# A change to a kernel

A Trainium2 kernel in raw Bass. Each change is traced through the code before it is run; then its result is given, and at the end why.

## The inputs

From the reference program:

~~~python
kernel_name = 'mk_gnn_resnorm_d1_gnn_r32_035ac2'
_drawn_inputs = setup_inputs
def setup_inputs(seed: int=0):
    np.random.seed(seed)
    _w = jnp.asarray
    def _rec_inputs():
        import jax
        import jax.numpy as jnp
        _gk = jax.random.key(seed)
        x = -0.000202 + 1 * jax.random.normal(jax.random.fold_in(_gk, 1), (50000, 128), jnp.float32)
        src = jax.random.randint(jax.random.fold_in(_gk, 2), (25000,), 0, 50000, jnp.int32)
        dst = jax.random.randint(jax.random.fold_in(_gk, 3), (25000,), 0, 50000, jnp.int32)
        _o = jnp.argsort(dst, stable=True)
        src = src[_o]
        dst = dst[_o]
        edge_weight = jax.random.uniform(jax.random.fold_in(_gk, 12), (25000,), jnp.float32, 0.0, 0.999998)
        return (x, src, dst, edge_weight)
    x, src, dst, edge_weight = _rec_inputs()
    def _L0_gnn_setup():
        import jax, jax.numpy as jnp
        import numpy as np
        N, E, H = (50000, 25000, 128)
        LN_EPS = 1e-05
        def layer_norm(x, gamma, beta):
            mu = jnp.mean(x, axis=-1, keepdims=True)
            var = jnp.mean((x - mu) ** 2, axis=-1, keepdims=True)
            return (x - mu) * jax.lax.rsqrt(var + LN_EPS) * gamma + beta
        key = jax.random.key(seed)
        ks = jax.random.split(key, 8)
        sc = 1.0 / np.sqrt(2 * H)
        return {'x': jax.random.normal(ks[0], (N, H), dtype=jnp.float32), 'edge_index': jax.random.randint(ks[1], (2, E), 0, N, dtype=jnp.int64), 'edge_weights': jax.random.uniform(ks[2], (E,), dtype=jnp.float32), 'msg_w': jax.random.normal(ks[3], (2 * H, H), dtype=jnp.float32) * sc, 'msg_b': jnp.zeros((H,), jnp.float32), 'msg_g': jnp.ones((H,), jnp.float32), 'msg_beta': jnp.zeros((H,), jnp.float32), 'upd_w': jax.random.normal(ks[4], (2 * H, H), dtype=jnp.float32) * sc, 'upd_b': jnp.zeros((H,), jnp.float32), 'upd_g': jnp.ones((H,), jnp.float32), 'upd_beta': jnp.zeros((H,), jnp.float32), 'gate_w': jax.random.normal(ks[5], (H, 1), dtype=jnp.float32) / np.sqrt(H), 'gate_b': jnp.zeros((1,), jnp.float32)}
    _L0_gnn_all = _L0_gnn_setup()
    _L0_gnn_in = {k: v for k, v in _L0_gnn_all.items() if k in ('msg_w', 'msg_b', 'msg_g', 'msg_beta', 'upd_w', 'upd_b', 'upd_g', 'upd_beta', 'gate_w', 'gate_b')}
    del _L0_gnn_all
    return {'x': x, 'src': src, 'dst': dst, 'edge_weight': edge_weight, 'L0_gnn_msg_w': _L0_gnn_in['msg_w'], 'L0_gnn_msg_b': _L0_gnn_in['msg_b'], 'L0_gnn_msg_g': _L0_gnn_in['msg_g'], 'L0_gnn_msg_beta': _L0_gnn_in['msg_beta'], 'L0_gnn_upd_w': _L0_gnn_in['upd_w'], 'L0_gnn_upd_b': _L0_gnn_in['upd_b'], 'L0_gnn_upd_g': _L0_gnn_in['upd_g'], 'L0_gnn_upd_beta': _L0_gnn_in['upd_beta'], 'L0_gnn_gate_w': _L0_gnn_in['gate_w'], 'L0_gnn_gate_b': _L0_gnn_in['gate_b']}
def setup_inputs(seed=0):
    import zlib
    import numpy as np
    out = dict(_drawn_inputs(seed))
    spreads = {'L0_gnn_msg_b': (0.0, 0.8),
     'L0_gnn_msg_g': (1.0, 0.6),
     'L0_gnn_msg_beta': (0.0, 0.8),
     'L0_gnn_upd_b': (0.0, 0.1),
     'L0_gnn_upd_g': (1.0, 0.2),
     'L0_gnn_upd_beta': (0.0, 0.298)}
    factors = {}
    for name, (base, spread) in spreads.items():
        noise = np.random.default_rng([zlib.crc32(name.encode()), seed]).standard_normal(out[name].shape)
        drawn = base * np.exp(spread * noise) if base else spread * noise
        out[name] = jnp.asarray(drawn.astype(out[name].dtype))
    for name, factor in factors.items():
        out[name] = (out[name] * factor).astype(out[name].dtype)
    return out
~~~

## The kernel

This version passes the check below. Parts that the changes do not touch are left out, as marked.

~~~python
from contextlib import ExitStack
import concourse.bass as bass
import numpy as np
from concourse import mybir
ALU = mybir.AluOpType
ACT = mybir.ActivationFunctionType
AX = mybir.AxisListType
F32 = mybir.dt.float32
I32 = mybir.dt.int32
BF16 = mybir.dt.bfloat16
P = 128
T = 4
LN_EPS = 1e-05
COUNT_EPS = 1e-08
REACH = 9
HALF = P // 2
SPAN = (T - 1) * HALF + P
FAR = float(1 << 20)
# ... lines 19 to 21 left out
HEAD = 2
SLOTS = 4
ROW = P + 1
def tiles(ap):
    return ap.rearrange("p (t h) -> p t h", h=P)
class Step:
    def __init__(self, c, m=None, unroll=1):
        self.c, self.m, self.unroll = c, m, unroll
    def back(self, n):
        return Step(self.c - n, self.m, self.unroll)
    def over(self, n):
        return Step(self.c // n, self.m, self.unroll // n if self.m is not None else 1)
    def at(self, a=1, b=0):
        return a * self.c + b if self.m is None else self.m * (a * self.unroll) + (a * self.c + b)
    def inside(self, low, high):
        return self.m is not None or low <= self.c < high
# ... lines 38 to 40 left out
def gnn_kernel(nc, x, src, dst, edge_weight, msg_w, msg_b, msg_g, msg_beta,
               upd_w, upd_b, upd_g, upd_beta, gate_w, gate_b, consts, out):
    N, H = x.shape
    E, = src.shape
    ET = -(-E // P)
# ... lines 46 to 49 left out
    NK = NB // 2
    assert NB == 2 * NK and NK == EG and EG % 2 == 1
    WT = NB * T
# ... lines 53 to 57 left out
    C_IDENT, C_IOTA, C_PLACE, C_BOUND, C_BOUNDC, C_TBASE, C_BASE, C_PART, C_LIMIT, C_WIN, C_END = const_columns(WT)
    with ExitStack() as ctx:
        def sb(name, shape, dt=F32):
            return ctx.enter_context(nc.sbuf_tensor(name, shape, dt))
        def psum(name):
            return ctx.enter_context(nc.psum_tensor(name, [P, 512], F32))
        def sem(name):
            return ctx.enter_context(nc.semaphore(name))
        rows_dram = nc.dram_tensor("rows_scratch", [MSG0 + NB * BN, ROW], F32, kind="Internal").ap()
        const_in = sb("const_in", [P, C_END])
        ident = const_in[:, C_IDENT:C_IDENT + P]
# ... lines 69 to 73 left out
        weights = sb("weights", [P, 4, P])
# ... lines 75 to 78 left out
        gate_bias = sb("gate_bias", [P, 1])
# ... lines 80 to 95 left out
        window = [sb(f"window{s}", [P, T * ROW]) for s in range(4)]
# ... lines 97 to 123 left out
        def sel_out(n):
            return (ps_h, ps_x, ps_t)[n // 3][:, n % 3 * ROW:(n % 3 + 1) * ROW]
        def u_tile(j, n):
            return ps_u[:, (j // 2) * 512 + (j % 2) * ROW:][:, 0:n]
        u_by_bank = ps_u[:].rearrange("p (a c) -> p a c", a=2)[:, :, 0:2 * ROW].rearrange(
            "p a (t h) -> p a t h", h=ROW)
        u_gates = u_by_bank[:, :, :, P:ROW]
        w_mean = sb("w_mean", [P, 4])
        bias_in = sb("bias_in", [P, 2, P])
        bias_mean = sb("bias_mean", [P, 2])
        upd_bias = sb("upd_bias", [P, P])
# ... lines 135 to 137 left out
        gate_b_in = sb("gate_b_in", [P, 1])
        halo_i = sb("halo_i", [P, 2, P + 2 * REACH], I32)
        halo = sb("halo", [P, 2, P + 2 * REACH])
        next_i = sb("next_i", [P, 2], I32)
        first_next = sb("first_next", [P, 2])
        first = sb("first", [P, 2])
        src_i = sb("src_i", [P, 2, P], I32)
        src_f = sb("src_f", [P, 2, P])
# ... lines 146 to 153 stand in the diff
        odd_sum = sb("odd_sum", [P, 1])
        sel = sb("sel", [P, 2, 2 * T * P])
        sel_rhs = sb("sel_rhs", [P, 2, ROW])
        fine = sb("fine", [P, 2 * T])
        fine_out = sb("fine_out", [P, 2 * T, P])
        starts = sb("starts", [P, 2 * T])
        ends = sb("ends", [P, T])
        block_start = sb("block_start", [P, 1])
# ... lines 162 to 172 stand in the diff
        block_starts_ready, starts_T, starts_ready = sem("block_starts_ready"), sem("starts_T"), sem("starts_ready")
        pads_stored = sem("pads_stored")
        met, weight_T, zeros_ready, sum_chain = sem("met"), sem("weight_T"), sem("zeros_ready"), sem("sum_chain")
        general_copied, slot_seen = sem("general_copied"), sem("slot_seen")
        general_gathered = [[sem(f"general_{side}{s}") for s in range(2)] for side in ("src", "dst")]
        group_loaded, group_hot, group_summed = sem("group_loaded"), sem("group_hot"), sem("group_summed")
        block_summed, sums_read, sums_ready, sums_stored = (
            sem("block_summed"), sem("sums_read"), sem("sums_ready"), sem("sums_stored"))
        walk_sems = []
        def walk_sem(name):
            walk_sems.append(sem(name))
            return walk_sems[-1]
        gathered = [[sem(f"gathered_{side}{s}") for s in range(SLOTS)] for side in ("src", "dst")]
# ... lines 186 to 206 left out
        def wait(eng, semaphore, value):
            if not (isinstance(value, int) and value <= 0):
                eng.wait_ge(semaphore, value)
        def walk(eng, step, last_lag, unroll=2):
            count = (NK - 1 - last_lag - 2) // unroll
# ... lines 212 to 214 left out
            with eng.Fori(0, count) as m:
                for c in range(start, start + unroll):
                    step(Step(c, m, unroll))
            for c in range(NK - 1, NK + last_lag):
                step(Step(c))
        def edge(task, at, lag):
            g = at.back(lag)
            if g.inside(HEAD, EG):
                task(g)
        def node(task, at, lag, b):
            k = at.back(lag)
            if k.inside(0, NK):
                task(k, b)
        def all_edges(eng, task):
            for g in range(3):
                task(Step(g))
            with eng.Fori(0, (EG - 3) // 2) as m:
                for c in range(3, 5):
                    task(Step(c, m, 2))
        def meet(eng, n):
            eng.drain().then_inc(met, 1)
            eng.wait_ge(met, 5 * n)
            eng.drain()
        def restart(eng, n):
            meet(eng, 2 * n - 1)
            if eng is nc.sync:
                for s in walk_sems:
                    eng.sem_clear(s)
            meet(eng, 2 * n)
# ... lines 244 to 267 stand in the diff
                             (next_i[full - 1:full, 1:2], row(dst, (ET - 1) * P, 1)),
                             (halo_i[1:P, 0, 0:REACH], before[0:P - 1]),
                             (halo_i[0:full, 1, 0:REACH], before[P - 1:]),
                             (halo_i[full:full + 1, 1, 0:REACH], row(dst, (ET - 1) * P - REACH, REACH)),
                             (halo_i[:, 0, REACH + P:], after[0:P]),
# ... lines 273 to 281 stand in the diff
            def block_rows(t, q, half=None):
                first_row = LAST if isinstance(q, int) and q == NB - 1 else q * BN
                if half is None:
                    return t[bass.ds(first_row, BN), :].rearrange("(j p) h -> p j h", p=P)
                return t[bass.ds(first_row + half * (BN // 2), BN // 2), :].rearrange("(j p) h -> p j h", p=P)
            def load_x(k, b):
                slot = 2 * (k.c % 2) + b
                wait(sp, y_ready, k.at(2, b - 3))
# ... lines 290 to 292 left out
            def pair_ready(k):
                wait(sp, u_done, k.at(4, -4))
# ... lines 295 to 297 left out
                else:
                    later = k.back(-1)
                    sp.wait_ge(rows_stored[later.c % 2], later.over(2).at(16, 16))
            def load_window(k, b, at):
                slot = 2 * (k.c % 2) + b
                for i in range(2):
                    sp.dma_start(window[slot][FIXED:P, :].rearrange("p (a i h) -> p i a h", i=2, h=ROW)[:, i],
                                 rows_dram[bass.ds(at + i * HALF, 2 * P), :].rearrange(
                                     "(a p) h -> p a h", p=P)[0:P - FIXED]).then_inc(win_loaded[slot], 16)
            def load_node_rows(k, b):
                slot = 2 * (k.c % 2) + b
                for i in range(2):
                    sp.dma_start(window[slot][:].rearrange("p (i a h) -> p i a h", i=2, h=ROW)[:, i],
# ... lines 311 to 317 left out
            def store_rows(g):
                sp.wait_ge(rows_ready, g.at(1, 1))
                sp.dma_start(rows_dram[bass.ds(g.at(BN, EDGE0), BN), :].rearrange("(j p) h -> p j h", p=P),
                             msg_rows[g.c % 2][:].rearrange("p (j h) -> p j h", h=ROW)).then_inc(
                                 rows_stored[g.c % 2], 16)
            def step(at, by_window=True):
                node(load_x, at, 2, 1)
                node(store_out, at, 4, 0)
                edge(store_rows, at, 0)
# ... lines 327 to 339 left out
            def sum_by_node():
# ... lines 341 to 345 left out
                with sp.Fori(0, NB) as q:
                    with sp.Fori(0, EG) as g:
                        sp.wait_ge(group_summed, q * EG + g + 1)
                        sp.dma_start(window[0][:].rearrange("p (j h) -> p j h", h=ROW),
                                     rows_dram[bass.ds(g * BN + EDGE0, BN), :].rearrange(
                                         "(j p) h -> p j h", p=P)).then_inc(group_loaded, 16)
                    sp.wait_ge(sums_ready, q + 1)
# ... lines 353 to 372 stand in the diff
                sp.wait_ge(rows_stored[s], 16 * ((EG + 1 - s) // 2))
        @block.gpsimd
        def _(pool):
            def gather_rows(rows, j, offsets):
                return nc.gpsimd.indirect_dma_start(rows[:, j * P:(j + 1) * P], None, x,
                                                    bass.IndirectOffsetOnAxis(ap=offsets, axis=0))
            def gather(g):
                s = g % SLOTS
                for side, read in enumerate((src_in, dst_in)):
                    wait(pool, read, g - SLOTS + 1)
                    for j in range(side * T, (side + 1) * T):
                        gather_rows(pair_rows[s], j, gather_idx[:, g, j:j + 1]).then_inc(gathered[side][s], 16)
            def gather_again(g):
                s = g.c % 2
                wait(pool, src_in, g.at(1, -1))
                wait(pool, dst_in, g.at(1, -1))
# ... lines 389 to 398 left out
            with is_general(pool):
                for side in range(2):
                    for s in range(SLOTS):
                        pool.wait_ge(gathered[side][s], 16 * T)
                restart(pool, 1)
                all_edges(pool, gather_again)
                restart(pool, 2)
            for g in range(SLOTS, EG):
                gather(g)
# ... lines 408 to 423 stand in the diff
                nc.scalar.copy(xsT[g.c % 2][:], ps_xs[:]).then_inc(xsT_ready, 1)
            def xdT_of(g):
                act.wait_ge(dst_in, g.at(1, 1))
                wait(act, z_done, g.at(1, -1))
                nc.scalar.copy(xdT[g.c % 2][:], ps_xd[:]).then_inc(xdT_ready, 1)
# ... lines 429 to 440 left out
            def emT_of(g):
                act.wait_ge(zn_back, g.at(1, 1))
                wait(act, mup_done, g.at(1, -1))
                nc.scalar.activation(emT[g.c % 2][:], ps_xs[:], ACT.Relu, bias=columns[:, 1:2],
                                     scale=columns[:, 0:1]).then_inc(emT_ready, 1)
            def xT_of(k, b):
                act.wait_ge(x_in, k.at(2, b + 1))
                wait(act, u_done, k.at(4, 2 * b - 2))
                nc.scalar.copy(xT[b][:], ps_x[:]).then_inc(xT_ready, 1)
# ... lines 450 to 460 left out
            def gates(k, b):
                act.wait_ge(u_done, k.at(4, 2 * b + 2))
                if k.m is None:
                    wait(act, gate_chain, k.at(4, 2 * b - 3))
                nc.scalar.activation(gate_exp[b][:].rearrange("p (a t) -> p a t", a=2).unsqueeze(3), u_gates,
                                     ACT.Exp, bias=gate_bias[:], scale=-1.0).then_inc(gate_exp_ready, 1)
# ... lines 467 to 473 left out
            def u_norm(k, b, a):
                if a == 0:
                    act.wait_ge(u_rstd_ready, k.at(2, b + 1))
                    wait(act, un_in, k.at(2, b - 1))
# ... lines 478 to 485 left out
            def hT_of(k, b):
                act.wait_ge(un_in, k.at(2, b + 1))
                wait(act, h_back, k.at(2, b - 1))
# ... lines 489 to 492 left out
                nc.scalar.activation(y_ln[b][:], y_small[b][:, 4], ACT.Ln, bias=LN_EPS / 4,
                                     scale=1.0 / P).then_inc(y_ln_ready, 1)
# ... lines 495 to 510 stand in the diff
                node(first_norms, at, 4, 1)
                node(other_norms, at, 4, 1)
# ... lines 513 to 533 left out
                edge(emT_of, at, 0)
                node(u_ln_of, at, 3, 1)
                node(gates, at, 3, 1)
# ... lines 537 to 549 stand in the diff
            def tile(t, j):
                return t[:, j * P:(j + 1) * P]
            def table_transposes(i, table, ps):
                pe.wait_ge(table_in, i + 1)
# ... lines 554 to 560 stand in the diff
            pe.wait_ge(sel_ready, 1)
            for n in range(2 * T):
                for c in range(2):
# ... lines 564 to 566 left out
            pe.wait_ge(params_ready, 1)
            def mean_weights():
                table_transposes(3, mean_weight, ps_u[:, 256:512])
            def general_and_starts():
# ... lines 571 to 573 left out
                nc.tensor.transpose(ps_t[0:1, 0:P], block_start[:], ident).then_inc(starts_T, 1)
            def bias(bank, rows):
                nc.tensor.matmul(bank, ones_bf[:], rows[:].rearrange("p t h -> p (t h)"),
                                 start=True, stop=False, skip_group_check=True)
            def pair_side(g, side, bank, rows, landed):
                s = g.c % len(rows)
                pe.wait_ge(landed[side][s], g.over(len(rows)).at(16 * T, 16 * T))
                for j in range(T):
                    last = nc.tensor.transpose(tile(bank, j), tile(rows[s], side * T + j), ident)
                return last
            def src_transposes(g, rows=pair_rows, landed=gathered):
                wait(pe, emT_ready, g.at())
                pair_side(g, 0, ps_xs, rows, landed).then_inc(src_in, 1)
            def dst_transposes(g, rows=pair_rows, landed=gathered):
                wait(pe, xdT_ready, g.at())
                pair_side(g, 1, ps_xd, rows, landed).then_inc(dst_in, 1)
            def message(g):
                pe.wait_ge(xsT_ready, g.at(1, 1))
                pe.wait_ge(xdT_ready, g.at(1, 1))
                wait(pe, rows_ready, g.at())
                bias(ps_z[:], msg_bias)
                for j in range(T):
                    nc.tensor.matmul(tile(ps_z, j), tile(xsT[g.c % 2], j), w_src, start=False, stop=False,
                                     skip_group_check=True)
                    last = nc.tensor.matmul(tile(ps_z, j), tile(xdT[g.c % 2], j), w_dst, start=False, stop=True,
                                            skip_group_check=True)
                last.then_inc(z_done, 1)
            def message_transposes(g):
                pe.wait_ge(zn_ready, g.at(1, 1))
                for j in range(T):
                    last = nc.tensor.transpose(tile(ps_xs, j), tile(zn[g.c % 2], j), ident)
                last.then_inc(zn_back, 1)
            def message_update(g):
                pe.wait_ge(emT_ready, g.at(1, 1))
                for j in range(T):
                    last = nc.tensor.matmul(tile(ps_z, j), tile(emT[g.c % 2], j), u_msg, start=True, stop=True)
                last.then_inc(mup_done, 1)
            def x_transposes(k, b):
                slot = 2 * (k.c % 2) + b
                pe.wait_ge(x_loaded[slot], k.over(2).at(16, 16))
                wait(pe, xT_ready, k.at(2, b))
# ... lines 615 to 617 left out
            def update(k, b, a):
# ... lines 619 to 622 left out
                wait(pe, un_ready, k.at(4, 2 * b - 1 + a))
# ... lines 624 to 634 left out
            def update_transposes(k, b):
                pe.wait_ge(un_ready, k.at(4, 2 * b + 2))
                wait(pe, hT_ready, k.at(2, b))
                for j in range(T):
                    last = nc.tensor.transpose(tile(ps_t, j), tile(un[b], j), ident)
                last.then_inc(un_in, 1)
            def back_transposes(k, b):
                pe.wait_ge(hT_ready, k.at(2, b + 1))
                wait(pe, y_ready, k.at(2, b))
                for j in range(T):
                    last = nc.tensor.transpose(tile(ps_h, j), tile(hT[b], j), ident)
                last.then_inc(h_back, 1)
            def general_edge(g):
                src_transposes(g, general_rows, general_gathered)
                dst_transposes(g, general_rows, general_gathered)
                message(g)
                message_transposes(g)
                message_update(g)
            def head(between=()):
                g = Step(0)
                src_transposes(g)
                dst_transposes(g)
                message(g)
                for task in between[0:1]:
                    task()
                message_transposes(g)
                message_update(g)
                dst_transposes(Step(1))
# ... lines 663 to 676 stand in the diff
                edge(message_update, at, 1)
                edge(src_transposes, at, 0)
                node(first_update, at, 3, 0)
# ... lines 680 to 682 left out
                edge(message, at, 0)
# ... lines 684 to 688 left out
                edge(message_transposes, at, 0)
            def sum_by_node():
                banks = (ps_t[:], xT[0][:]), (ps_x[:, 0:T], xT[0][:, 0:T])
                with pe.Fori(0, NB) as q:
# ... lines 693 to 695 left out
                    with pe.Fori(0, EG) as g:
                        pe.wait_ge(group_hot, q * EG + g + 1)
                        for i in range(T):
                            for j in range(T):
                                nc.tensor.matmul(tile(ps_t, j), tile(sum_hot[i], j),
                                                 window[0][:, i * ROW:i * ROW + P],
# ... lines 702 to 704 left out
                        last.then_inc(group_summed, 1)
                    for bank, zeros in banks:
                        last = nc.tensor.matmul(bank, ones[:], zeros, start=False, stop=True, skip_group_check=True)
# ... lines 708 to 713 stand in the diff
                last.then_inc(weight_T, 1)
                all_edges(pe, general_edge)
                pe.wait_ge(zeros_ready, 1)
# ... lines 717 to 722 stand in the diff
            links = [0]
            def link(instruction):
                links[0] += 1
# ... lines 726 to 741 stand in the diff
            for s in range(4):
                v.memset(window[s][0:1, :].rearrange("p (j h) -> p j h", h=ROW)[:, :, P:ROW], ALWAYS)
            dve.wait_ge(pads_ready, 4)
            dve.wait_ge(keys_loaded, 16 * 6)
            here = halo[:, :, REACH:REACH + P]
            v.tensor_copy(src_f[:], src_i[:]).then_inc(table_in, 1)
            link(v.tensor_copy(here, halo_i[:, :, REACH:REACH + P]))
            v.scalar_tensor_tensor(dst_idx_f[:], here, FAR, here, ALU.is_lt, ALU.mult).then_inc(table_in, 1)
            v.tensor_copy(first[:], halo[:, :, REACH:REACH + 1].rearrange("p c a -> p (c a)")).then_inc(table_in, 1)
            for i in range(2):
                dve.wait_ge(table_T, i + 1)
# ... lines 753 to 770 stand in the diff
            for i in range(3):
# ... lines 772 to 777 stand in the diff
                link(v.scalar_tensor_tensor(bias_sum[:, i], bias_part[:, i], mask[i], bias_sum[:, i - 1],
                                            ALU.mult, ALU.add))
            v.tensor_copy(msg_bias[:], bias_sum[:, 2].unsqueeze(1).to_broadcast([P, T, P])).then_inc(params_ready, 1)
            dve.wait_ge(edges_loaded, 16 * 12)
            v.tensor_copy(first_next[:], next_i[:])
            v.tensor_copy(sel_rhs[:, :, 0:P], here)
            v.tensor_copy(sel_rhs[:, :, P:ROW], const_in[:, C_TBASE:C_TBASE + 2].unsqueeze(2))
            link(v.memset(first[0:1, 0:1], -1.0))
            bound = const_in[:, C_BOUND:C_BOUND + 2 * T * P]
            for c in range(2):
                last = v.tensor_scalar(sel[:, c], bound, first_next[:, c:c + 1], None, ALU.is_le)
            link(last)
            for c in range(2):
                last = v.scalar_tensor_tensor(sel[:, c], bound, first[:, c:c + 1], sel[:, c], ALU.is_gt, ALU.mult)
# ... lines 792 to 816 stand in the diff
                v.tensor_tensor(odd[:, 0], here, halo[:, :, REACH + 1:REACH + 1 + P], ALU.is_gt)
                link(v.tensor_tensor(odd[:, 1], here, halo[:, :, 2 * REACH:2 * REACH + P], ALU.is_equal))
                v.memset(odd[:, 2], 0.0)
                link(v.scalar_tensor_tensor(odd[:, 1], here, FAR, odd[:, 1], ALU.is_lt, ALU.mult))
                dve.wait_ge(sel_done, 1)
                for n in range(2 * T):
                    last = v.tensor_scalar(fine_out[:, n], sel_out(n)[:, 0:P],
# ... lines 824 to 829 stand in the diff
                steps = const_in[:, C_WIN:C_WIN + T]
                v.tensor_tensor(ends[:], starts[:, T:2 * T], steps, ALU.subtract)
                link(v.tensor_tensor(starts[:, 0:T], starts[:, 0:T], steps, ALU.subtract))
                link(v.tensor_reduce(block_start[:], starts[:, 0:T], AX.X, ALU.min))
                link(v.tensor_scalar(ends[:], ends[:], float(P - FIXED), block_start[:], ALU.subtract, ALU.is_gt))
                v.tensor_copy(odd[0:NB, 2, 0, 0:T], ends[0:NB])
                link(v.tensor_tensor(odd[0:NB, 2, 1, 0:1], block_start[0:NB], const_in[0:NB, C_LIMIT:C_LIMIT + 1],
                                     ALU.is_gt))
                v.tensor_reduce(odd_sum[:], odd[:].rearrange("p a b c -> p (a b c)"), AX.X, ALU.add).then_inc(
                    odd_ready, 1)
                v.tensor_scalar(block_start[:], block_start[:], float(EDGE0), None, ALU.add).then_inc(
                    block_starts_ready, 1)
            def general_and_starts():
                dve.wait_ge(odd_done, 1)
                link(v.tensor_scalar(general[:], ps_u[:, 1023:1024], 1.0, None, ALU.min))
# ... lines 845 to 847 left out
            def by_row(column):
                return column.unsqueeze(2).to_broadcast([P, T, P])
            def z_norm(g):
                dve.wait_ge(z_rstd_ready, g.at(1, 1))
                wait(dve, zn_back, g.at(1, -1))
                v.tensor_tensor(tiles(zn[g.c % 2][:]), tiles(ps_z[:]), by_row(z_rstd[:]), ALU.mult).then_inc(
                    zn_ready, 1)
            def rows(g):
                dve.wait_ge(mup_done, g.at(1, 1))
                wait(dve, rows_stored[g.c % 2], g.over(2).at(16))
                r = msg_rows[g.c % 2][:].rearrange("p (j h) -> p j h", h=ROW)
                v.tensor_tensor(r[:, :, 0:P], tiles(ps_z[:]), by_row(weight_col[:, bass.ds(g.at(T), T)]), ALU.mult)
                v.tensor_copy(r[:, :, P:ROW], dst_col[:, bass.ds(g.at(T), T)].unsqueeze(2)).then_inc(rows_ready, 1)
            def one_hots(k, b):
                slot = 2 * (k.c % 2) + b
                dve.wait_ge(win_loaded[slot], k.over(2).at(32, 32))
                wait(dve, u_done, k.at(4, 2 * b - 2))
                w = window[slot][:].rearrange("p (j h) -> p j h", h=ROW)
                v.scalar_tensor_tensor(tiles(onehot[b][:]), w[:, :, P:ROW].to_broadcast([P, T, P]),
                                       block_base[:, bass.ds(k.at(2, b), 1)], tiles(iota_block),
                                       ALU.subtract, ALU.is_equal).then_inc(hot_ready, 1)
            def residual(k, b):
                gates = gate_small[b]
                dve.wait_ge(gate_chain, k.at(4, 2 * b + 2))
                v.scalar_tensor_tensor(gates[:, 2], gates[:, 1], 2.0, gates[:, 1], ALU.add, ALU.mult).then_inc(
# ... lines 873 to 884 left out
            def small_sums(y_block, gate_block):
                if gate_block is not None:
                    n, c = gate_block
                    dve.wait_ge(gate_exp_ready, n.at(2, c + 1))
                    v.tensor_scalar(gate_small[c][:, 0], gate_exp[c][:], 2.0, 1.0, ALU.mult, ALU.add).then_inc(
                        gate_chain, 1)
                if y_block is not None:
# ... lines 892 to 895 left out
                    v.scalar_tensor_tensor(small[:, 1], gate_small[b][:, 2], P * LN_EPS / 4, stats[:, :, 2],
                                           ALU.mult, ALU.add).then_inc(y_chain, 1)
# ... lines 898 to 900 left out
                if y_block is not None:
                    dve.wait_ge(y_chain, k.at(8, 4 * b + 3))
                    v.scalar_tensor_tensor(small[:, 2], small[:, 0], P / 4.0, small[:, 0], ALU.mult, ALU.mult)
                    v.tensor_tensor(small[:, 3], small[:, 1], stats[:, :, 5], ALU.add).then_inc(y_chain, 1)
                    v.scalar_tensor_tensor(small[:, 5], small[:, 0], -0.5, stats[:, :, 1],
                                           ALU.mult, ALU.add).then_inc(y_mean_ready, 1)
                    dve.wait_ge(y_chain, k.at(8, 4 * b + 4))
                    v.tensor_tensor(small[:, 4], small[:, 2], small[:, 3], ALU.add).then_inc(y_var_ready, 1)
# ... lines 909 to 913 left out
            def result(k, b):
                dve.wait_ge(y_rstd_ready, k.at(2, b + 1))
                dve.wait_ge(y_mean_ready, k.at(2, b + 1))
                wait(dve, out_stored[b], k.at(16))
                for j in range(T):
                    cols = slice(j * P, (j + 1) * P)
                    last = v.tensor_scalar(out_rows[b][:, cols], y[b][:, cols], y_small[b][:, 5, j:j + 1],
                                           y_rstd[b][:, j:j + 1], ALU.subtract, ALU.mult)
                last.then_inc(out_ready, 1)
            def whole_edge(g):
                z_norm(g)
                rows(g)
            def head(between=()):
                z_norm(Step(0))
# ... lines 928 to 937 stand in the diff
                node(result, at, 4, 0)
                node(y_halves, at, 4, 1)
                node(one_hots, at, 2, 0)
                edge(rows, at, 0)
# ... lines 942 to 947 left out
            def sum_by_node():
                v.memset(xT[0][:], 0.0).then_inc(zeros_ready, 1)
                for j in range(T):
                    last = v.tensor_scalar(iota_block[0:1, j * P:(j + 1) * P], iota_row[0:1, :], float(j * P), None,
                                           ALU.add)
                link(last)
                for j in range(T):
                    v.tensor_scalar(block_nodes[:, j * P:(j + 1) * P], iota_row, float(j * P), None, ALU.add)
                    last = v.tensor_scalar(node_col[:, j:j + 1], const_in[:, C_TBASE:C_TBASE + 1], 1.0 / P,
                                           float(j * P), ALU.mult, ALU.add)
                last.then_inc(sum_chain, 1)
                with dve.Fori(0, NB) as q:
                    with dve.Fori(0, EG) as g:
                        dve.wait_ge(sum_chain, 5 * q + 1)
                        dve.wait_ge(group_loaded, q * (16 * EG) + g * 16 + 16)
                        for i in range(T):
                            last = v.tensor_scalar(sum_hot[i][:], block_nodes[:],
                                                   window[0][:, i * ROW + P:(i + 1) * ROW], None, ALU.is_equal)
# ... lines 966 to 968 left out
                    v.tensor_scalar(node_recip[:, 0], ps_x[:, 0:T], COUNT_EPS, None, ALU.add).then_inc(sum_chain, 1)
# ... lines 970 to 972 left out
                    v.scalar_tensor_tensor(node_recip[:, 2], ps_x[:, 0:T], 0.0, node_recip[:, 1],
                                           ALU.is_gt, ALU.mult).then_inc(sum_chain, 1)
                    dve.wait_ge(sum_chain, 5 * q + 4)
                    r = msg_rows[0][:].rearrange("p (j h) -> p j h", h=ROW)
                    v.tensor_tensor(r[:, :, 0:P], tiles(ps_t[:]), by_row(node_recip[:, 2]), ALU.mult).then_inc(
                        sums_read, 1)
                    dve.wait_ge(sums_read, q + 2)
                    v.tensor_tensor(r[:, :, 0:P], r[:, :, 0:P], upd_bias[:].unsqueeze(1).to_broadcast([P, T, P]),
                                    ALU.add)
                    v.tensor_copy(r[:, :, P:ROW], node_col[:].unsqueeze(2)).then_inc(sums_ready, 1)
# ... lines 983 to 990 stand in the diff
                all_edges(dve, whole_edge)
# ... lines 992 to 997 stand in the diff
    wt = blocks * T
    at = const_columns(wt)
    c = np.zeros((P, at[-1]), np.float32)
    rows = np.arange(P, dtype=np.float32)
# ... lines 1002 to 1011 left out
    c[:, at[1]:at[2]] = rows[None, :]
# ... lines 1013 to 1015 left out
    c[:, at[5]] = rows * P
    c[:, at[5] + 1] = (rows + P) * P
# ... lines 1018 to 1022 left out
_INS = ["x", "src", "dst", "edge_weight", "L0_gnn_msg_w", "L0_gnn_msg_b", "L0_gnn_msg_g", "L0_gnn_msg_beta",
# ... lines 1024 to 1038 left out
~~~

## The check

Each version is built for the chip and then run in the instruction-level simulator with its race detector on. The run must end, and the outputs must be finite and agree with the reference within bounds. A version can fail by a data race, a semaphore race, a deadlock, NaN or inf, wrong values, a read of memory that it has not written, or a refusal by the build. The simulator fills memory that was never written with NaN and refuses most reads of bytes that still belong to an earlier tile. The race detector takes semaphore waits and drains, with what follows from them, as order. Queue order serves between TensorE's matmuls and transposes, except in the row-tile case below; on another engine it does not order a compute instruction's write after an earlier compute instruction's read, whatever the distance. It also counts as data races, when nothing orders them, two engines on one PSUM bank and 32-partition quadrant, reads included; two matmuls from different row tiles of one tiling mode into one bank and quadrant; and two Pool instructions in which different Q7 cores both read or both write the same 16 partitions, the cores being counted from each operand's start partition. A wait on an engine's compute instruction covers its earlier compute instructions. Most reads of SBUF or PSUM bytes last written under another tensor's name are refused, padding included.

## Change 1, to the kernel above

~~~diff
--- before.py
+++ after.py
@@ -146,8 +146,8 @@
         dst_idx_f = sb("dst_idx_f", [P, 2, P])
         weight_f = sb("weight_f", [P, 2, P])
         mean_weight = sb("mean_weight", [P, 2, P])
-        same = [sb(f"same{s}", [P, 2, P + REACH], BF16) for s in range(3)]
-        count_side = [sb(f"count_side{s}", [P, 2, P], BF16) for s in range(2)]
+        equal = sb("equal", [P, 2, P + 2 * REACH - 1])
+        count_side = [sb(f"count_side{s}", [P, 2, P + REACH - 1]) for s in range(2)]
         count = sb("count", [P, 2, P])
         recip = sb("recip", [P, 2, P])
         odd = sb("odd", [P, 3, 2, P])
@@ -162,11 +162,12 @@
         general = sb("general", [P, 1])
         general_i = sb("general_i", [P, 1], I32)
         pad_rows = sb("pad_rows", [P, ROW])
-        loaded, edges_loaded, consts_loaded = sem("loaded"), sem("edges_loaded"), sem("consts_loaded")
+        ident_loaded, tables_loaded, places_loaded = sem("ident_loaded"), sem("tables_loaded"), sem("places_loaded")
+        loaded, edges_loaded, weights_loaded = sem("loaded"), sem("edges_loaded"), sem("weights_loaded")
         pads_ready = sem("pads_ready")
         table_in, table_T = sem("table_in"), sem("table_T")
         keys_loaded = sem("keys_loaded")
-        setup_chain, count_chain = sem("setup_chain"), sem("count_chain")
+        setup_chain = sem("setup_chain")
         sel_ready, sel_done = sem("sel_ready"), sem("sel_done")
         odd_ready, odd_done = sem("odd_ready"), sem("odd_done")
         idx_ready, params_ready = sem("idx_ready"), sem("params_ready")
@@ -244,24 +245,25 @@
         def is_general(eng):
             eng.wait_ge(starts_ready, 1)
             return eng.If(eng.value_load(general_i[0:1, 0:1], min_val=0, max_val=1) > 0)
+        def row(v, a, n):
+            return v[a:a + n].rearrange("(a q) -> a q", a=1)
+        def spread(eng, v, buffer, semaphore):
+            full, over = ET - P - 1, E - (ET - 1) * P
+            v2 = v[0:(ET - 1) * P].rearrange("(t q) -> t q", q=P)
+            eng.dma_start(buffer[:, 0, :], v2[0:P]).then_inc(semaphore, 16)
+            eng.dma_start(buffer[0:full, 1, :], v2[P:]).then_inc(semaphore, 16)
+            eng.dma_start(buffer[full:full + 1, 1, 0:over], row(v, (ET - 1) * P, over)).then_inc(semaphore, 16)
         block = ctx.enter_context(nc.Block())
         @block.sync
         def _(sp):
-            full, over = ET - P - 1, E - (ET - 1) * P
+            full = ET - P - 1
             by_tile = dst[0:(ET - 1) * P].rearrange("(t q) -> t q", q=P)
             before = dst[P - REACH:P - REACH + (ET - 2) * P].rearrange("(t q) -> t q", q=P)[:, 0:REACH]
             after = dst[P:(ET - 1) * P].rearrange("(t q) -> t q", q=P)[:, 0:REACH]
-            def row(v, a, n):
-                return v[a:a + n].rearrange("(a q) -> a q", a=1)
-            def spread(v, buffer, semaphore):
-                v2 = v[0:(ET - 1) * P].rearrange("(t q) -> t q", q=P)
-                sp.dma_start(buffer[:, 0, :], v2[0:P]).then_inc(semaphore, 16)
-                sp.dma_start(buffer[0:full, 1, :], v2[P:]).then_inc(semaphore, 16)
-                sp.dma_start(buffer[full:full + 1, 1, 0:over], row(v, (ET - 1) * P, over)).then_inc(semaphore, 16)
-            sp.dma_start(const_in[:], consts).then_inc(consts_loaded, 16)
+            sp.dma_start(ident, consts[:, C_IDENT:C_IDENT + P]).then_inc(ident_loaded, 16)
+            sp.wait_ge(pads_ready, 1)
+            spread(sp, src, src_i, keys_loaded)
             sp.wait_ge(pads_ready, 4)
-            spread(src, src_i, keys_loaded)
-            spread(dst, halo_i[:, :, REACH:REACH + P], keys_loaded)
             with nc.allow_non_contiguous_dma(reason="a word for each tile"):
                 for a, b in ((next_i[:, 0:1], after[0:P, 0:1]),
                              (next_i[0:full - 1, 1:2], after[P:, 0:1]),
@@ -273,9 +275,10 @@
                              (halo_i[0:full - 1, 1, REACH + P:], after[P:]),
                              (halo_i[full - 1:full, 1, REACH + P:], row(dst, (ET - 1) * P, REACH))):
                     sp.dma_start(a, b).then_inc(edges_loaded, 16)
-            spread(edge_weight, weight_f, edges_loaded)
-            sp.wait_ge(params_ready, 1)
+            spread(sp, edge_weight, weight_f, edges_loaded)
+            sp.dma_start(const_in[:, C_IOTA:C_BOUND], consts[:, C_IOTA:C_BOUND]).then_inc(places_loaded, 16)
             pads = [*range(0, EDGE0, P), *range(PAD0, MSG0, P)]
+            sp.wait_ge(pads_ready, 5)
             for a in pads:
                 sp.dma_start(rows_dram[a:a + P, :], pad_rows[:]).then_inc(pads_stored, 16)
             sp.wait_ge(pads_stored, 16 * len(pads))
@@ -353,20 +356,20 @@
                     sp.dma_start(rows_dram[bass.ds(q * BN + MSG0, BN), :].rearrange("(j p) h -> p j h", p=P),
                                  msg_rows[0][:].rearrange("p (j h) -> p j h", h=ROW)).then_inc(sums_stored, 16)
                 sp.wait_ge(sums_stored, 16 * (NB + 1))
-            def head():
-                for g in range(HEAD):
-                    store_rows(Step(g))
-            head()
+            store_rows(Step(0))
             with is_general(sp):
+                store_rows(Step(1))
                 for s in range(2):
                     sp.wait_ge(rows_stored[s], 16)
                 restart(sp, 1)
                 all_edges(sp, store_rows)
                 sum_by_node()
                 restart(sp, 2)
-                head()
+                store_rows(Step(0))
+                store_rows(Step(1))
                 walk(sp, lambda at: step(at, by_window=False), 4)
             with sp.Else():
+                store_rows(Step(1))
                 walk(sp, step, 4)
             for s in range(2):
                 sp.wait_ge(out_stored[s], 16 * NK)
@@ -408,16 +411,19 @@
         @block.scalar
         def _(act):
             with nc.allow_non_contiguous_dma(reason="vectors of 128 as columns"):
-                act.dma_start(weights[:, 0:2], msg_w.rearrange("(a k) h -> k a h", a=2)).then_inc(loaded, 16)
-                act.dma_start(weights[:, 2:4], upd_w.rearrange("(a k) h -> k a h", a=2)).then_inc(loaded, 16)
+                act.wait_ge(pads_ready, 2)
+                spread(act, dst, halo_i[:, :, REACH:REACH + P], keys_loaded)
+                act.dma_start(weights[:, 0:2], msg_w.rearrange("(a k) h -> k a h", a=2)).then_inc(weights_loaded, 16)
+                act.dma_start(weights[:, 2:4], upd_w.rearrange("(a k) h -> k a h", a=2)).then_inc(weights_loaded, 16)
+                for i, v in enumerate((msg_b, upd_b)):
+                    act.dma_start(bias_in[:, i, :], v.rearrange("(a h) -> a h", a=1).to_broadcast([P, P])).then_inc(
+                        weights_loaded, 16)
+                act.dma_start(const_in[:, C_BOUND:C_END], consts[:, C_BOUND:C_END]).then_inc(tables_loaded, 16)
                 act.dma_start(u_x_gate[:, P:ROW], gate_w).then_inc(loaded, 16)
                 for i, v in enumerate((msg_g, msg_beta, upd_g, upd_beta)):
                     act.dma_start(columns[:, i:i + 1], v.rearrange("(h a) -> h a", a=1)).then_inc(loaded, 16)
                 act.dma_start(gate_b_in[:],
                               gate_b.rearrange("(h a) -> h a", a=1).to_broadcast([P, 1])).then_inc(loaded, 16)
-                for i, v in enumerate((msg_b, upd_b)):
-                    act.dma_start(bias_in[:, i, :], v.rearrange("(a h) -> a h", a=1).to_broadcast([P, P])).then_inc(
-                        loaded, 16)
             def xsT_of(g):
                 act.wait_ge(src_in, g.at(1, 1))
                 wait(act, z_done, g.at(1, -1))
@@ -495,16 +501,18 @@
             def y_rstd_of(k, b):
                 act.wait_ge(y_ln_ready, k.at(2, b + 1))
                 nc.scalar.activation(y_rstd[b][:], y_ln[b][:], ACT.Exp, scale=-0.5).then_inc(y_rstd_ready, 1)
-            def whole_edge(g):
+            def to_rstd(g):
                 xsT_of(g)
                 xdT_of(g)
                 z_squares(g)
                 z_ln_of(g)
                 z_rstd_of(g)
+            def whole_edge(g):
+                to_rstd(g)
                 emT_of(g)
             def head():
-                for g in range(HEAD):
-                    whole_edge(Step(g))
+                whole_edge(Step(0))
+                to_rstd(Step(1))
             def step(at):
                 node(u_rstd_of, at, 4, 1)
                 node(xT_of, at, 3, 0)
@@ -537,13 +545,19 @@
             act.add_instruction(mybir.InstLoadActFuncSet(
                 name=nc.get_next_instruction_name(), engine=mybir.EngineType.Activation,
                 act_func_set_id=LN_EXP_SET))
-            act.wait_ge(loaded, 16 * 10)
+            act.wait_ge(loaded, 16 * 6)
+            act.wait_ge(params_ready, 1)
+            for s in range(4):
+                nc.scalar.copy(window[s][0:1, :].rearrange("p (j h) -> p j h", h=ROW)[:, :, 0:P],
+                               upd_bias[0:1].unsqueeze(1).to_broadcast([1, T, P]))
             head()
             with is_general(act):
+                emT_of(Step(1))
                 restart(act, 1)
                 all_edges(act, whole_edge)
                 restart(act, 2)
                 head()
+            emT_of(Step(1))
             walk(act, step, 5)
         @block.tensor
         def _(pe):
@@ -554,7 +568,7 @@
                 for c in range(2):
                     last = nc.tensor.transpose(ps[:, c * P:(c + 1) * P], table[:, c, :], ident)
                 last.then_inc(table_T, 1)
-            pe.wait_ge(consts_loaded, 16)
+            pe.wait_ge(ident_loaded, 16)
             for i, (table, ps) in enumerate(((src_f, ps_t[:, 0:256]), (dst_idx_f, ps_u[:, 512:768]),
                                              (halo[:, :, REACH:REACH + P], ps_u[:, 0:256]))):
                 table_transposes(i, table, ps)
@@ -663,14 +677,10 @@
                 src_transposes(Step(1))
                 for task in between[1:2]:
                     task()
-                for n in range(1, HEAD):
-                    g = Step(n)
-                    if n > 1:
-                        src_transposes(g)
-                        dst_transposes(g)
-                    message(g)
-                    message_transposes(g)
-                    message_update(g)
+                message(Step(1))
+            def rest_of_head():
+                message_transposes(Step(1))
+                message_update(Step(1))
             def step(at):
                 node(back_transposes, at, 4, 0)
                 edge(dst_transposes, at, 0)
@@ -708,6 +718,7 @@
                     last.then_inc(block_summed, 1)
             head((mean_weights, general_and_starts))
             with is_general(pe):
+                rest_of_head()
                 restart(pe, 1)
                 for c in range(2):
                     last = nc.tensor.transpose(ps_u[:, c * P:(c + 1) * P], weight_f[:, c, :], ident)
@@ -717,6 +728,7 @@
                 sum_by_node()
                 restart(pe, 2)
                 head()
+            rest_of_head()
             walk(pe, step, 4, unroll=SLOTS)
         @block.vector
         def _(dve):
@@ -726,16 +738,14 @@
                 instruction.then_inc(setup_chain, 1)
                 dve.wait_ge(setup_chain, links[0])
             v = nc.vector
+            v.memset(src_i[:], 0).then_inc(pads_ready, 1)
             v.memset(halo_i[:], int(FAR)).then_inc(pads_ready, 1)
             v.memset(next_i[:], int(FAR)).then_inc(pads_ready, 1)
-            v.memset(src_i[:], 0).then_inc(pads_ready, 1)
             v.memset(weight_f[:], 0.0).then_inc(pads_ready, 1)
             v.memset(ones[:], 1.0)
             v.memset(ones_bf[:], 1.0)
             v.memset(pad_rows[:, 0:P], 0.0)
-            v.memset(pad_rows[:, P:ROW], FAR)
-            v.memset(count_side[0][:], 1.0)
-            v.memset(count_side[1][:], 0.0)
+            v.memset(pad_rows[:, P:ROW], FAR).then_inc(pads_ready, 1)
             for s in range(4):
                 last = v.memset(window[s][0:FIXED, :], 0.0)
             link(last)
@@ -753,18 +763,13 @@
                 v.tensor_copy(gather_idx[:, :, i * T:(i + 1) * T],
                               (ps_t[:, 0:ET], ps_u[:, 512:512 + ET])[i].rearrange("p (g t) -> p g t", t=T)).then_inc(
                                   idx_ready, 1)
-            dve.wait_ge(loaded, 16 * 10)
-            dve.wait_ge(consts_loaded, 16)
+            dve.wait_ge(weights_loaded, 16 * 4)
             v.tensor_reduce(bias_mean[:], bias_in[:], AX.X, ALU.add)
             link(v.tensor_reduce(w_mean[:], weights[:], AX.X, ALU.add))
             v.tensor_scalar(bias_mean[:], bias_mean[:], -1.0 / P, None, ALU.mult)
             link(v.tensor_scalar(w_mean[:], w_mean[:], -1.0 / P, None, ALU.mult))
-            v.tensor_scalar(gate_bias[:], gate_b_in[:], -1.0, None, ALU.mult)
             v.tensor_scalar(bias_left[:, 0], bias_in[:, 0], bias_mean[:, 0:1], None, ALU.add)
             link(v.tensor_scalar(upd_bias[:], bias_in[:, 1], bias_mean[:, 1:2], None, ALU.add))
-            for s in range(4):
-                v.tensor_copy(window[s][0:1, :].rearrange("p (j h) -> p j h", h=ROW)[:, :, 0:P],
-                              upd_bias[0:1].unsqueeze(1).to_broadcast([1, T, P]))
             for i, centred in enumerate((w_src, w_dst, u_x_gate[:, 0:P], u_msg)):
                 last = v.tensor_scalar(centred, weights[:, i], w_mean[:, i:i + 1], None, ALU.add)
             link(last)
@@ -772,6 +777,7 @@
                 link(v.tensor_copy(bias_part[:, i], bias_left[:, i]))
                 if i < 2:
                     link(v.tensor_tensor(bias_left[:, i + 1], bias_left[:, i], bias_part[:, i], ALU.subtract))
+            dve.wait_ge(tables_loaded, 16)
             mask = [const_in[:, C_PART + i:C_PART + i + 1] for i in range(3)]
             link(v.tensor_scalar(bias_sum[:, 0], bias_part[:, 0], mask[0], None, ALU.mult))
             for i in (1, 2):
@@ -792,25 +798,25 @@
             last.then_inc(sel_ready, 1)
             v.tensor_copy(halo[:, :, 0:REACH], halo_i[:, :, 0:REACH])
             link(v.tensor_copy(halo[:, :, REACH + P:], halo_i[:, :, REACH + P:]))
-            def equal(d):
-                return v.tensor_tensor(same[d % 3][:, :, 0:P + d], halo[:, :, REACH - d:REACH + P],
-                                       halo[:, :, REACH:REACH + P + d], ALU.is_equal).then_inc(count_chain, 1)
-            equal(1)
-            for d in range(1, REACH + 1):
-                if d < REACH:
-                    wait(dve, count_chain, 3 * d - 3)
-                    equal(d + 1)
-                for side, at in enumerate((d, 0)):
-                    dve.wait_ge(count_chain, max(1, 3 * d - 3 + side))
-                    v.tensor_tensor(count_side[side][:], count_side[side][:], same[d % 3][:, :, at:at + P],
-                                    ALU.add).then_inc(count_chain, 1)
-            dve.wait_ge(count_chain, 3 * REACH)
-            link(v.tensor_tensor(count[:], count_side[0][:], count_side[1][:], ALU.add))
+            link(v.tensor_tensor(equal[:], halo[:, :, 0:P + 2 * REACH - 1], halo[:, :, 1:P + 2 * REACH],
+                                 ALU.is_equal))
+            for c in range(2):
+                before = equal[:, c, 0:REACH + P - 1]
+                behind = equal[:, c, REACH:P + 2 * REACH - 1][:, ::-1]
+                v.tensor_tensor_scan(count_side[0][:, c, 0:REACH + P - 1], before, before, 0.0, ALU.mult, ALU.add)
+                last = v.tensor_tensor_scan(count_side[1][:, c, 0:P + REACH - 1][:, ::-1], behind, behind, 0.0,
+                                            ALU.mult, ALU.add)
+            link(last)
+            link(v.scalar_tensor_tensor(count[:], count_side[0][:, :, REACH - 1:REACH - 1 + P], 1.0,
+                                        count_side[1][:, :, 0:P], ALU.add, ALU.add))
             link(v.tensor_scalar(recip[:], count[:], COUNT_EPS, None, ALU.add))
             link(v.reciprocal(recip[:], recip[:]))
             link(v.scalar_tensor_tensor(recip[:], count[:], 0.0, recip[:], ALU.is_gt, ALU.mult))
             v.tensor_tensor(mean_weight[:], weight_f[:], recip[:], ALU.mult).then_inc(table_in, 1)
             def windows():
+                dve.wait_ge(loaded, 16 * 6)
+                v.tensor_scalar(gate_bias[:], gate_b_in[:], -1.0, None, ALU.mult)
+                dve.wait_ge(places_loaded, 16)
                 dve.wait_ge(table_T, 4)
                 v.tensor_copy(dst_col[:], ps_u[:, 0:ET])
                 link(v.tensor_copy(weight_col[:], ps_u[:, 256:256 + ET]))
@@ -824,6 +830,7 @@
                                            const_in[:, C_BOUNDC + n:C_BOUNDC + n + 1], None, ALU.is_lt, ALU.add,
                                            accum_out=fine[:, n:n + 1])
                 link(last)
+            def block_starts():
                 for n in range(2 * T):
                     last = v.tensor_tensor(starts[:, n:n + 1], sel_out(n)[:, P:ROW], fine[:, n:n + 1], ALU.add)
                 link(last)
@@ -928,10 +935,9 @@
                 for task in between[0:1]:
                     task()
                 rows(Step(0))
-                for task in between[1:2]:
+                for task in between[1:]:
                     task()
-                for g in range(1, HEAD):
-                    whole_edge(Step(g))
+                z_norm(Step(1))
             def step(at):
                 node(residual, at, 4, 1)
                 edge(z_norm, at, 0)
@@ -983,8 +989,9 @@
                     v.tensor_scalar(block_nodes[:], block_nodes[:], float(BN), None, ALU.add).then_inc(sum_chain, 1)
                     dve.wait_ge(sums_ready, q + 1)
                     v.tensor_scalar(node_col[:], node_col[:], float(BN), None, ALU.add).then_inc(sum_chain, 1)
-            head((windows, general_and_starts))
+            head((windows, block_starts, general_and_starts))
             with is_general(dve):
+                rows(Step(1))
                 restart(dve, 1)
                 dve.wait_ge(weight_T, 1)
                 link(v.tensor_copy(weight_col[:], ps_u[:, 0:ET]))
@@ -992,6 +999,7 @@
                 sum_by_node()
                 restart(dve, 2)
                 head()
+            rows(Step(1))
             walk(dve, step, 4)
 def constants(n_nodes):
     blocks = -(-n_nodes // (T * P))
~~~

### Trace

1. Hunks in order.
 - Buffers: `same` becomes `equal` [P,2,145] fp32; `count_side` becomes [P,2,136] fp32.
 - Semaphores: `consts_loaded` and `count_chain` go; `ident_loaded`, `tables_loaded`, `places_loaded`, `weights_loaded` come.
 - `row` and `spread` move out. SP loads `const_in` in parts, `src`, the word pieces and weights; pad stores wait `pads_ready` 5.
 - SP stores `Step(1)` inside both branches.
 - ACT loads `dst`, the matrices, biases and table columns; `loaded` drops to 6.
 - ACT splits `whole_edge`, writes row 0 of `window[s]`, and defers `emT_of(Step(1))`.
 - PE waits `ident_loaded` and splits `head` at `message(Step(1))`.
 - DVE reorders memsets, moves waits, counts by scans, splits `windows` into `block_starts`, and defers `rows(Step(1))`.

2. Memset against load. DVE's increments run `src_i` 1, `halo_i` 2, `next_i` 3, `weight_f` 4, `pad_rows` 5. SP spreads `src` after 1; ACT spreads `dst` after 2; SP writes the halo sides, `next_i` and `weight_f` after 4. Pad stores wait 5, on the second `pad_rows` memset, which also covers the first. DVE is the only incrementer, so no value can be met by another path. The two queues write disjoint columns of `halo_i`.

3. Load counts. `keys_loaded`: three from SP and three from ACT, 96, as `16 * 6` asks. `weights_loaded`: two matrices and two biases, 64. `loaded`: `gate_w`, four columns, `gate_b`, 96. `edges_loaded` still collects the word pieces and three weight pieces under the unchanged `16 * 12`. Each consumer waits for the full total, so intermediate DMA increments, which the Trainium skill says show nothing about which bytes landed, do not matter.

4. Does a constant get read before its part lands? PE's transposes use `ident`, after `ident_loaded`. DVE reads `C_PART`, `C_TBASE` and `C_BOUND`; all lie between `C_BOUND` and `C_END`, and `dve.wait_ge(tables_loaded, 16)` stands before the mask use and hence before `sel`. `C_BOUNDC`, `C_WIN` and `C_LIMIT` come later still. `C_IOTA` to `C_BOUND` is waited for in `windows`, ahead of `one_hots` and `sum_by_node`. The sel matmul body and PE's `general_and_starts` body are left out; the former's printed operands are `sel` and `sel_rhs`, prepared after `tables_loaded`.

5. Late parameters. `gate_bias` is now written in `windows` after `loaded` 96. ACT reads it in `gates` after `u_done`; the path is DVE's writes, then the `rows_ready` that PE's `message(Step(1))` waits for, then later PE updates. The same path carries the `gate_w` column of `u_x_gate` to PE, since DVE waited for `loaded` before `rows(Step(0))`. `columns` is read by ACT after its own `loaded` wait.

6. Row 0 of the windows, moved from DVE to ACT. DVE's zero memset is linked, `upd_bias` is linked, and `params_ready` is incremented later on DVE; ACT waits it, so both writes precede the copy. The ALWAYS memset touches columns `P:ROW`, the copy `0:P`. SP's `load_window` writes partitions `FIXED:P`. Can PE read row 0 too soon? `message` waits `xsT_ready`, an ACT instruction after the copies, so the window matmuls are covered. On the general path, `load_node_rows` overwrites whole windows only after `restart`, whose drains order it. ACT does the copy with one partition and fp32 SBUF operands, which it may access.

7. Does ACT's wait on `params_ready` form a cycle? DVE reaches it through `table_T` 1 and 2 (PE needs only `table_in` and ident), `weights_loaded` and `tables_loaded`; those DMAs were issued earlier on ACT's queue. None needs ACT compute, so the wait resolves.

8. The scans. `halo` is 146 wide, slices `0:145` and `1:146` give 145 flags, all columns written by three copies, two of them linked and `here` earlier. Forward: 136 flags, state = e*state+e. At index 8+p it is the run of equal neighbours before edge p. Example: three equal edges at p=0,1,2 give flags 9 and 10 set; forward values at 8,9,10 are 0,1,2. Backward over flags 9..144, reversed in and out: entry p belongs to flag 9+p, giving 2,1,0. Adding 1 gives 3,3,3.

9. Edge cases: p=0 sees nine flags back, p=127 sees nine ahead (entry 135 is flag 144). The flag `here == halo[2*REACH + p]` sends runs of ten or more to the general path, so below that no run is cut. Padding values FAR match one another, but their `weight_f` is 0 and the count is finite. The old memsets seeded 1 and 0; the new `1.0` scalar replaces them. Reads take `8:136` and `0:128`, all written. The two c trips touch separate halves; `link(last)` on the final scan covers the earlier ones. In both scans the inputs start at partition 0, so the mixed-quadrant hazard does not arise. The negative step is in the free dimension; whether the builder accepts that slice is not printed.

10. Split `windows`. `block_starts` reads `ps_h`, `ps_x`, `ps_t` after `rows(Step(0))`. In between PE writes `ps_xs`, `ps_xd`, `ps_z` and `ps_u`. PE's next write to `ps_t` is the transpose of `block_start`, made by DVE after those reads. `odd_ready` follows the reads too. So no bank is taken early.

11. Head, run by hand. PE: message 0, mean weights (`table_T` 4), transposes 0 after `zn_ready` 1, update 0, dst and src 1 after ACT's `xdT_ready` 1 and `emT_ready` 1, general, message 1 after `rows_ready` 1. DVE: z_norm 0, windows, rows 0 (`mup_done` 1), block starts, general (`odd_done`), z_norm 1 after `z_rstd_ready` 2. ACT: edge 0, then to rstd 1 after `z_done` 2. Each wait meets a producer earlier in its queue; `starts_ready` is set before z_norm 1, with its line left out.

12. Tail. After the branch PE transposes 1 (`zn_ready` 2), ACT `emT_of` 1 (`zn_back` 2), PE update 1 (`emT_ready` 2), DVE rows 1 (`mup_done` 2), SP store 1 (`rows_ready` 2). On the general branch all four do it before `restart`, then again after the second head. `gathered` uses `sem`, so it is not cleared and second-head waits still hold. Is `ps_z` overwritten under z_norm 1? Update 1 follows `emT_ready` 2, `zn_back` 2, `zn_ready` 2, which closes it.

13. Space: `equal` and the sides use 3336 bytes where 2668 stood, small growth; four new semaphores replace two.

14. Weighing: no fault was found. The riskiest access is ACT's row 0 write, closed by `act.wait_ge(params_ready, 1)` before it and `pe.wait_ge(xsT_ready, g.at(1, 1))` after. Remaining doubt is the reversed scan at build and left-out lines. The forecast is that it should pass.

Verdict before the run: it passes the check (chance of passing: 83 in 100).

### Result

The version passed the check. It also gave the right result on a Trainium2 chip.

## Why change 1 passed

A near version failed with a data race:

~~~text
RaceCondition: Single-core race (core 0)
READ(pad_rows) without proper synchronization with prior op WRITE(pad_rows) which is DVE instruction #7, but this READ is only synchronized with DVE instructions through #4. The current op is SDMA packets on HWDGE queue of SP (qSPDynamicHW) engines 0,1,2,3,4,5,6,7,8,9,10,11,12,13,14,15 (#17 on engine 0).
Prior Instruction I-5425 : DVE Memset out=[dt.float32@pad_rows_set:[[129, 128], [1, 128]]] mode=Const constant=0 
[cut]
~~~

From that version to this one:

~~~diff
--- before.py
+++ after.py
@@ -279,4 +279,5 @@
             sp.dma_start(const_in[:, C_IOTA:C_BOUND], consts[:, C_IOTA:C_BOUND]).then_inc(places_loaded, 16)
             pads = [*range(0, EDGE0, P), *range(PAD0, MSG0, P)]
+            sp.wait_ge(pads_ready, 5)
             for a in pads:
                 sp.dma_start(rows_dram[a:a + P, :], pad_rows[:]).then_inc(pads_stored, 16)
@@ -745,5 +746,5 @@
             v.memset(ones_bf[:], 1.0)
             v.memset(pad_rows[:, 0:P], 0.0)
-            v.memset(pad_rows[:, P:ROW], FAR)
+            v.memset(pad_rows[:, P:ROW], FAR).then_inc(pads_ready, 1)
             for s in range(4):
                 last = v.memset(window[s][0:FIXED, :], 0.0)
~~~

The easiest place to break is the pad stores. In the earlier kernel `sp.wait_ge(params_ready, 1)` stood before them and also ordered them after both `pad_rows` memsets. The change removes that wait so the stores can begin sooner. What replaces it is `sp.wait_ge(pads_ready, 5)`, with the fifth increment placed on `v.memset(pad_rows[:, P:ROW], FAR)`.

The near version lacked both lines, so SP's last relevant wait was `pads_ready` 4. DVE's first four instructions are the memsets of `src_i`, `halo_i`, `next_i` and `weight_f`; `ones` and `ones_bf` follow, and the memset of `pad_rows[:, 0:P]` is #7. The message says exactly this: the read of `pad_rows` is synchronized only through #4, while #7 wrote it. The fifth increment is on the next instruction, and by the check's rule a wait on an engine's compute instruction covers its earlier compute instructions, so both column ranges are ordered.

The stores read whole rows of 129 columns, so both memsets matter. The message names only #7; an error on the second memset was not printed. The deciding rule comes from the check and the message.

The trace in hindsight. The forecast was right. Step 2 decided it: the fifth increment sits on the second memset, and the pad stores wait for 5. It did not name the removed `params_ready` wait as the earlier protection.

Step 11 has one false line: "ACT: edge 0, then to rstd 1 after `z_done` 2". `to_rstd` opens with `xsT_of`, whose `z_done` wait for `Step(1)` has value 0 and is skipped; it needs `src_in` 2. `message(Step(1))` itself waits for `xsT_ready` 2 before it can give `z_done` 2, so the order as written would be a cycle.

The pass settles step 9's doubt about the reversed slice. Steps 4, 10 and 11 rested partly on left-out bodies. That the general branch ran is not shown by the result.

To carry over. When a wait on a late semaphore is removed to start DMAs earlier, list every buffer those DMAs read and count which of the writer's instructions the remaining wait covers, including writers that carried no increment.
